# A change to a kernel

A Trainium2 kernel in raw Bass. Each change is traced through the code before it is run; then its result is given, and at the end why.

## The inputs

The reference program's inputs, by name, type and shape:

~~~text
L0_attn_hidden_states: float32 [8, 256, 256]
L0_attn_wq: float32 [256, 2048]
L0_attn_wk: float32 [256, 512]
L0_attn_wv: float32 [256, 512]
L0_attn_wo: float32 [2048, 256]
L0_attn_query_scale: float32 [128]
L0_attn_key_scale: float32 [128]
L0_ffn_Wg: float32 [8, 256, 256]
L0_ffn_Wu: float32 [8, 256, 256]
L0_ffn_Wd: float32 [8, 256, 256]
L0_ffn_Ga: float32 [2, 256, 64]
L0_ffn_Gb: float32 [2, 64, 256]
L0_ffn_Ua: float32 [2, 256, 64]
L0_ffn_Ub: float32 [2, 64, 256]
L0_ffn_Da: float32 [2, 256, 64]
L0_ffn_Db: float32 [2, 64, 256]
L0_ffn_Wr: float32 [256, 8]
L0_ffn_temperature: float32 [1]
L0_c: float32 [8, 256]
L0_wmod: float32 [256, 1536]
~~~

## The kernel

This version passes the check below. Parts that the changes do not touch are left out, as marked.

~~~python
from contextlib import ExitStack
import numpy as np
import concourse.bass as bass
from concourse import mybir
F32 = mybir.dt.float32
F32R = mybir.dt.float32r
ALU = mybir.AluOpType
ACT = mybir.ActivationFunctionType
AX_X = mybir.AxisListType.X
P = 128
B, S, E = 8, 256, 256
H, KV, D = 16, 4, 128
G = H // KV
WIN, CAP, EPS = 128, 50.0, 1e-6
LN_EPS = 1e-5
NE, F, R, NL = 8, 256, 64, 2
TT = S // P
KT = E // P
NT = B * TT
SLOTS = H // 2
QKV = (2 * KV + H) * D
# ... lines 22 to 26 left out
ORDER = (NL, NL + 1, *range(NL), *range(NL + 2, NE))
LOW = {e: n for e, n in enumerate(ORDER) if n < NL}
# ... lines 29 to 40 left out
RING = 4
SLOT_PROJ = [[(0, 8)], [(0, 9), (0, 10)], [(0, 11)], [(1, 0), (1, 1)], [(1, 2)], [(1, 3), (1, 4)], [(1, 5)], [(1, 6), (1, 7)]]
SLOT_TURN = [[(0, 5)], [(0, 6)], [(0, 7)], [(0, 8), (0, 9)], [(1, 0)], [(1, 1), (1, 2)], [(1, 3)], [(1, 4)]]
ALL = B * SLOTS
LAST = ALL + 1
# ... lines 46 to 51 left out
LATE = NT // 4 - 1
# ... lines 53 to 57 left out
NEXT = 4
# ... lines 59 to 64 left out
SLOT_ROUTE = {ROUTE_FROM[g] + at: [(g, n)] for g in range(LATE - 1) for n, at in enumerate((0, 2, 3, 5, 6, 7, 8, 9, 10, 11, 12, 13, 14))}
SLOT_ROUTE_EXP = {ROUTE_FROM[g] + at: (g, n) for g in range(LATE) for n, at in enumerate((1, 3 if g == LATE - 1 else 4))}
SLOT_ROUTE |= {ROUTE_FROM[LATE - 1] + at: [(LATE - 1, n) for n in pieces] for at, pieces in
               {0: (0,), 3: (1, 2), 5: (3, 4), 6: (5, 6), 7: (7, 8), 8: (9, 10), 9: (11, 12)}.items()}
LATE_ROUTE = {2 * NEXT + 3: [0], 2 * NEXT + 4: [1, 2], 2 * NEXT + 5: [3, 4], 2 * NEXT + 6: [5, 6, 7], 2 * NEXT + 7: [8, 9, 10, 11, 12]}
LATE_ROUTE_EXP = {NEXT + 2: 0, NEXT + 3: 1}
LOW_STEPS = {NEXT + 1: [0, 1], NEXT + 2: [2], NEXT + 4: [3], NEXT + 5: [4, 5]}
# ... lines 72 to 88 left out
def live(s):
    return 0 <= s < ALL
# ... lines 91 to 101 left out
def second(s, place):
    b, i = divmod(s, SLOTS)
    return b - 1 if i == place and 1 <= b < B else None
# ... lines 105 to 128 left out
def down_before(d):
    m, half = divmod(d, 2)
    return max((2 * w + half for w in range(m) if TILES[w][1] == TILES[m][1]), default=None)
def build(nc, a, out):
    ctx = ExitStack()
    at = [-(-nc.sbuf_base // 32) * 32]
    def place(name, shape, dt, offset):
        return nc.alloc_sbuf_tensor_at(name, shape, dt, offset=offset)
    def sb(name, shape, dt=F32):
        offset = at[0]
        at[0] += -(-4 * int(np.prod(shape[1:])) // 32) * 32
        return place(name, shape, dt, offset)
    def ps(name, shape):
        return ctx.enter_context(nc.psum_tensor(name, shape, F32))
    def sem(name):
        return ctx.enter_context(nc.semaphore(name))
    with ctx:
        x_all = sb("x_all", [P, NT, E])
# ... lines 147 to 178 left out
        wo_at = at[0]
        wo_hi = sb("wo_hi", [P, H, E], F32R)
        wo_lo = sb("wo_lo", [P, H, E], F32R)
        k_at = [0, 0]
        kT_hi, kT_lo, vaug = [None, None], [None, None], [None, None]
        for par in (1, 0):
            k_at[par] = at[0]
# ... lines 186 to 188 left out
        qT_at = at[0]
# ... lines 190 to 193 left out
        probs_at = at[0]
# ... lines 195 to 198 left out
        gates_a = sb("gates_a", [P, 2, E])
        xn = sb("xn", [P, TT, E])
        w_at = at[0]
        w_hi = sb("w_hi", [P, CHUNKS, KT, CHUNK], F32R)
        w_lo = sb("w_lo", [P, CHUNKS, KT, CHUNK], F32R)
        prod_at = at[0]
        prod = sb("prod", [P, 2, 2, 4, D])
        rows_at = at[0]
        rows = sb("rows", [P, RING, 4, D])
        sq_at = at[0]
        sq = sb("sq", [P, 2, 4, D])
        h_hi = sb("h_hi", [P, KT, S], F32R)
        h_lo = sb("h_lo", [P, KT, S], F32R)
        cs_at = at[0]
        cs = sb("cs", [P, TT, 2, D])
        at[0] += 4 * 2 * E
        raw_at = at[0]
        raw_e = sb("raw_e", [P, 2, 6, F])
        h2f_at = at[0]
        h2f = [sb(f"h2f{b}", [P, KT, S]) for b in range(4)]
        BLOCK, HALF = 4 * KT * CHUNK, 4 * 6 * F
        kprod = place("kprod", [P, 2, 4, D], F32, probs_at + 4 * 4 * S)
        raw_p = place("raw_p", [P, CHUNKS, KT, CHUNK], F32, wo_at)
        spare = place("spare", [P, 4, 2 * E], F32, h2f_at)
        h2f += [place(f"h2f{b}", [P, KT, S], F32, raw_at + HALF + (b - 4) * BLOCK // 2) for b in (4, 5)]
        h2f += [place("h2f6", [P, KT, S], F32, w_at + 4 * BLOCK + HALF), place("h2f7", [P, KT, S], F32, probs_at)]
        h2_hi = [place(f"h2_hi{n}", [P, KT, 2 * S], F32R, w_at + n * BLOCK) for n in range(4)]
        h2_lo = [place(f"h2_lo{n}", [P, KT, 2 * S], F32R, w_at + (CHUNKS + n) * BLOCK) for n in range(4)]
        we_hi = [place("we_hi0", [P, 6, F], F32R, k_at[0]), place("we_hi1", [P, 6, F], F32R, w_at + 4 * BLOCK)]
        we_lo = [place("we_lo0", [P, 6, F], F32R, k_at[0] + HALF), place("we_lo1", [P, 6, F], F32R, w_at + (CHUNKS + 4) * BLOCK)]
        silu = place("silu", [P, 2, 2 * S], F32, prod_at)
        mid = place("mid", [P, 2, 2 * S], F32, prod_at + 4 * 4 * S)
        mid_hi = place("mid_hi", [P, 2, 2, 2 * S], F32R, rows_at)
        mid_lo = place("mid_lo", [P, 2, 2, 2 * S], F32R, sq_at)
        acc = [place(f"acc{n}", [P, 4, E], F32, offset) for n, offset in enumerate((cs_at, qT_at, qT_at + 4 * 4 * E, k_at[1]))]
        r_gt = [place(f"r_gt{n}", [P, 4, NE, NE], F32, offset) for n, offset in enumerate((raw_at + 10240, h2f_at, probs_at + BLOCK))]
# ... lines 235 to 242 stand in the diff
            kind, n = LOADS[c]
            return raw_p[:, n] if kind == "w" else raw_o[:, n % RAW_RING]
        wmod_sb = x_all[:, TT:TT + 6 * KT, :].rearrange("p (k j) e -> p k (j e)", k=KT)
        grow, gabs, gsgn, gfin = (spare[0:B, n, :] for n in range(4))
        gates_dram = nc.dram_tensor("gate_rows_dram", (B, 2 * E), F32, kind="Internal").ap()
        ps_proj = ps("ps_proj", [P, 2, 512])
        ps_turn = ps("ps_turn", [P, 2, 512])
        ps_s = ps("ps_s", [P, 2, 512])
        ps_o = ps("ps_o", [P, 512])
        ps_y = ps("ps_y", [P, 512])
        ps_g = [ps_proj[:, 0, :], ps_s[:, 0, :]]
        ps_u = [ps_proj[:, 1, :], ps_s[:, 1, :]]
        ps_d = [ps_turn[:, 1, :], ps_o[:]]
        ps_last = [ps_turn[:, 1, 0:E], ps_y[:, 0:E], ps_o[:, 0:E], ps_s[:, 0, 0:E]]
        x_in = [sem("x_first"), sem("x_second"), sem("x_rest")]
        raw_in = [sem(f"raw_in{n}") for n in range(len(LOADS))]
        expert_in = [sem("expert_in0"), sem("expert_in1")]
        wmod_in = [sem("wmod_first"), sem("wmod_rest")]
        ident_in = sem("ident_in")
        zeroed = sem("zeroed")
        powers_in = sem("powers_in")
# ... lines 264 to 269 stand in the diff
        mod_rows = sem("mod_rows")
        mod_ready = sem("mod_ready")
        gate_rows = sem("gate_rows")
        gates_out = sem("gates_out")
        gates_in = [sem("gates_in0"), sem("gates_in1")]
        gates_b_in = sem("gates_b_in")
        c_in = sem("c_in")
        prologue_done = sem("prologue_done")
        w_first = sem("w_first")
        w_hi_done = sem("w_hi_done")
        w_lo_done = sem("w_lo_done")
        ln_dve = sem("ln_dve")
        veps_done = sem("veps_done")
        ln_rstd = sem("ln_rstd")
        ln_done = sem("ln_done")
        h_turned = sem("h_turned")
        h_mod = sem("h_mod")
        h_hi_done = sem("h_hi_done")
        h_split = sem("h_split")
        proj_ready = sem("proj_ready")
        head_square, head_rotated, head_rooted, head_eps, head_inverse, head_sum, head_q, head_k, head_knorm, head_turned, head_hi, head_lo = (
            sem(f"head_{v}") for v in ("square", "rotated", "rooted", "eps", "inverse", "sum", "q", "k", "knorm", "turned", "hi", "lo"))
        square_ready = sem("square_ready")
        rotated = sem("rotated")
        root_ready = sem("root_ready")
        eps_added = sem("eps_added")
        rnorm_ready = sem("rnorm_ready")
        rot_sum = sem("rot_sum")
        rows_ready = sem("rows_ready")
        rope_turned = sem("rope_turned")
        v_ready = sem("v_ready")
        k_hi = sem("k_hi")
        k_split = sem("k_split")
        q_hi = sem("q_hi")
        q_split = sem("q_split")
        scores_ready = sem("scores_ready")
# ... lines 306 to 314 left out
        y_ready = sem("y_ready")
# ... lines 316 to 337 left out
        we_hi_done = sem("we_hi_done")
        we_split = sem("we_split")
# ... lines 340 to 356 left out
        def _(sp):
            sp.dma_start(x_all[:, 0:TT, :], a["x"][:, 0:TT, :]).then_inc(x_in[0], 16)
            sp.dma_start(wmod_sb[:, :, 0:2 * E], a["wmod"][:, :, 0:2 * E]).then_inc(wmod_in[0], 16)
            def weights(c):
                kind, n = LOADS[c]
                sp.dma_start(raw_w(c), a["wqkv"][:, n] if kind == "w" else a["wo"][:, n]).then_inc(raw_in[c], 16)
            for c in range(2):
                weights(c)
            sp.dma_start(cs[:], a["cs"]).then_inc(cs_in, 16)
            for c in range(2, 4):
                weights(c)
            sp.dma_start(wmod_sb[:, :, 2 * E:], a["wmod"][:, :, 2 * E:]).then_inc(wmod_in[1], 16)
            for c in range(4, len(LOADS) - 1):
                weights(c)
            sp.wait_ge(mod_rows, 1)
            sp.dma_start(x_all[:, TT:2 * TT, :], a["x"][:, TT:2 * TT, :]).then_inc(x_in[1], 16)
            sp.dma_start(x_all[:, 2 * TT:NT, :], a["x"][:, 2 * TT:NT, :]).then_inc(x_in[2], 16)
            sp.dma_start(wr[:], a["wr"]).then_inc(small_in, 16)
            sp.dma_start(tri[:], a["tri"]).then_inc(small_in, 16)
            sp.dma_start(temp[:], a["temp"]).then_inc(small_in, 16)
            sp.wait_ge(w_lo_done, CHUNKS + 1)
            weights(len(LOADS) - 1)
            sp.wait_ge(gate_rows, 5)
            sp.dma_start(gates_dram, gfin).then_inc(gates_out, 16)
            sp.wait_ge(gates_out, 16)
            def gate(b):
                sp.dma_start(gates_a[:, b % 2, :], gates_dram[b, 0:E].unsqueeze(0).broadcast_to([P, E])).then_inc(gates_in[b % 2], 16)
            def expert(e):
                sp.dma_start(raw_e[:, e % 2], a["we"][:, e]).then_inc(expert_in[e % 2], 16)
            gate(0)
            gate(1)
            sp.wait_ge(w_lo_done, len(LOADS))
            expert(0)
            for b in range(2, B):
                sp.wait_ge(y_gated, b - 1)
                gate(b)
            sp.wait_ge(h2_split, 1 + max(BATCH_OF_H2.index(b) for b in (4, 5)))
            sp.wait_ge(router, 2 * STEPS)
            expert(1)
            sp.wait_ge(we_first, 2)
# ... lines 397 to 404 stand in the diff
                expert(e)
            for n in range(LATE):
                sp.wait_ge(final_add, 2 * n + 2)
                sp.dma_start(out[:, 4 * n:4 * n + 4, :], acc[n][:]).then_inc(out_done, 16)
            for at_t in range(4):
                sp.wait_ge(first_add, at_t + 1) if at_t < 2 else sp.wait_ge(last_add, at_t - 1)
                sp.dma_start(out[:, 4 * LATE + at_t, :], acc[LATE][:, at_t, :]).then_inc(out_done, 16)
            sp.wait_ge(out_done, 16 * (LATE + 4))
        @block.tensor
        def _(pe):
            def three(dst, hi, lo, w_h, w_l, first, last):
                pe.matmul(dst, hi, w_h, start=first, stop=False, skip_group_check=True)
                pe.matmul(dst, hi, w_l, start=False, stop=False, skip_group_check=True)
                return pe.matmul(dst, lo, w_h, start=False, stop=last, skip_group_check=True)
            def modulation_columns(dst, blocks):
                for j, block_of in enumerate(blocks):
                    for et in range(KT):
                        for k in range(KT):
                            at = block_of * E + et * P
                            mm = pe.matmul(dst[:, (2 * j + et) * B:(2 * j + et + 1) * B], wmod_sb[:, k, at:at + P],
                                           scT[:, k, :], start=(j == 0 and et == 0 and k == 0), stop=(k == KT - 1),
                                           skip_group_check=True)
                mm.then_inc(mod_cols, 1)
            def bank_free(n, bank):
                key = before(n, bank)
                if key is None:
                    return
                kind, *of = key
                if kind == "h":
                    pe.wait_ge(h_split, of[0] + 1)
                elif kind == "h2":
                    pe.wait_ge(h2_mod, 2 * of[0] + 2)
                elif kind == "l":
                    pe.wait_ge(logits_read, of[0] + 1)
# ... lines 439 to 446 left out
            def turn_h(b):
# ... lines 448 to 452 left out
                for k in range(KT):
                    for t in range(TT):
                        mm = pe.transpose(ps_turn[:, bank, k * S + t * P:k * S + (t + 1) * P], xn[:, t, k * P:(k + 1) * P], ident[:])
                mm.then_inc(h_turned, 1)
            def turn_rows(b, r):
# ... lines 458 to 460 left out
                for i in range(4):
                    mm = pe.transpose(ps_turn[:, bank, i * P:(i + 1) * P], rows[:, nth(b, r) % RING, i, :], ident[:])
                mm.then_inc(rope_turned, 1)
            def turn_head(r):
# ... lines 465 to 468 left out
                for i in range(4):
                    mm = pe.transpose(ps_turn[:, bank, i * P:(i + 1) * P], rows[:, r, i, :], ident[:])
                mm.then_inc(head_turned, 1)
            def turn_o(s):
# ... lines 473 to 475 left out
                for t in range(TT):
                    for h in range(2):
                        mm = pe.transpose(ps_turn[:, bank, (2 * t + h) * P:(2 * t + h + 1) * P], o_rows[:, t, h, :], ident[:])
                mm.then_inc(o_turned, 1)
            def project(b, p):
# ... lines 481 to 494 left out
                for k in range(KT):
                    mm = three(ps_proj[:, u % 2, :], h_hi[:, k, t * P:(t + 1) * P], h_lo[:, k, t * P:(t + 1) * P],
                               w_hi[:, c, k, :], w_lo[:, c, k, :], k == 0, k == KT - 1)
                mm.then_inc(proj_ready, 1)
            def scores(s):
# ... lines 500 to 509 left out
                for t in range(TT):
                    q = slice(2 * pair, 2 * pair + 2)
                    mm = three(ps_s[:, t, :], kT_hi[b % 2][:, t, g, :], kT_lo[b % 2][:, t, g, :],
                               qT_hi[g % 2][:, q, :].rearrange("p h s -> p (h s)"),
                               qT_lo[g % 2][:, q, :].rearrange("p h s -> p (h s)"), True, True)
                mm.then_inc(scores_ready, 1)
            def weighted(s, t):
# ... lines 517 to 524 left out
                for h in range(2):
                    for k in range(TT):
                        at = (2 * k + h) * S + t * P
                        mm = pe.matmul(ps_o[:, h * (D + 1):(h + 1) * (D + 1)], probs[:, s % 2, at:at + P],
                                       vaug[b % 2][:, k, i // 2, :], start=(h == 0 and k == 0), stop=(k == TT - 1),
                                       skip_group_check=True)
                mm.then_inc(pv_ready, 1)
            def out_proj(s):
# ... lines 533 to 538 left out
                for t in range(TT):
                    for h in range(2):
                        mm = three(ps_y[:, t * E:(t + 1) * E], oT_hi[:, t, h, :], oT_lo[:, t, h, :],
                                   wo_hi[:, 2 * pair + h, :], wo_lo[:, 2 * pair + h, :],
                                   pair == 0 and t == 0 and h == 0, pair == SLOTS - 1 and h == 1)
                if pair == SLOTS - 1:
                    mm.then_inc(y_ready, 1)
            def turn_h2(b):
# ... lines 547 to 549 left out
                for k in range(KT):
                    for t in range(TT):
                        mm = pe.transpose(ps_turn[:, bank, k * S + t * P:k * S + (t + 1) * P], xn[:, t, k * P:(k + 1) * P], ident[:])
                mm.then_inc(h2_turned, 1)
            def router_logits(b):
# ... lines 555 to 558 left out
                for t in range(TT):
                    for k in range(KT):
                        mm = pe.matmul(ps_turn[:, bank, t * NE:(t + 1) * NE], h2f[b][:, k, t * P:(t + 1) * P], wr[:, k, :],
                                       start=(t == 0 and k == 0), stop=(k == KT - 1), skip_group_check=True)
                mm.then_inc(logits_ready, 1)
            def up(g):
# ... lines 565 to 575 left out
                else:
                    pe.wait_ge(exp_done, ALL)
                for dst, w0 in ((ps_g[pair], 0), (ps_u[pair], 2)):
                    for k in range(KT):
                        mm = three(dst, we_hi[e % 2][:, w0 + k, f * P:(f + 1) * P], we_lo[e % 2][:, w0 + k, f * P:(f + 1) * P],
                                   h2_hi[n][:, k, :], h2_lo[n][:, k, :], k == 0, k == KT - 1)
                    mm.then_inc(gu_ready, 1)
            def down(d):
                m, half = divmod(d, 2)
                e, n = TILES[m]
                bank = down_bank(d)
                pe.wait_ge(we_split, 3 * e + 1)
                pe.wait_ge(mid_split, 2 * m + 2)
                if (was := last_with(down_bank, d)) is not None:
                    pe.wait_ge(acc_done, 2 * was + 2)
                elif bank == 0:
                    bank_free(len(TURN_LIST), 1)
                else:
                    pe.wait_ge(o_rows_ready, TT * ALL)
                for t in range(2):
                    at_t = slice((2 * half + t) * P, (2 * half + t + 1) * P)
                    dst = ps_d[bank][:, t * E:(t + 1) * E]
                    if m == len(TILES) - 1:
                        dst = ps_last[2 * half + t]
                        if (half, t) == (0, 1):
                            pe.wait_ge(we_added, 3 * NL)
                        if (half, t) == (1, 1):
                            pe.wait_ge(mid_done, d)
                    for f in range(2):
                        mm = three(dst, mid_hi[:, m % 2, f, at_t], mid_lo[:, m % 2, f, at_t],
                                   we_hi[e % 2][:, 4 + f, :], we_lo[e % 2][:, 4 + f, :],
                                   f == 0 and (t == 0 or m == len(TILES) - 1), f == 1)
                    if m == len(TILES) - 1:
                        mm.then_inc(last_ready, 1)
                if m < len(TILES) - 1:
                    mm.then_inc(down_ready, 1)
# ... lines 612 to 626 stand in the diff
                if live(s):
                    scores(s)
                if live(s - 2):
                    turn_o(s - 2)
                if live(s - 1):
                    weighted(s - 1, 0)
                for bb, p in units[:1]:
                    project(bb, p)
                for g in SLOT_UP.get(s, ())[:1]:
                    up(g)
                if live(s - 1):
                    weighted(s - 1, 1)
                for bb, r in turns[:ahead(s)]:
                    turn_rows(bb, r)
                for bb, p in units[1:]:
                    project(bb, p)
                for bb, r in turns[ahead(s):]:
                    turn_rows(bb, r)
                if turns_h(s):
                    turn_h(s // SLOTS + 1)
                if (b2 := second(s, 6)) is not None:
                    turn_h2(b2)
                if (b2 := second(s, 7)) is not None:
                    router_logits(b2)
                for d in SLOT_DOWN.get(s, ()):
                    down(d)
                if live(s - 2):
                    out_proj(s - 2)
                for g in SLOT_UP.get(s, ())[1:]:
                    up(g)
            def keep_busy(count):
                for _ in range(count):
                    pe.matmul(ps_s[:, 1, 0:P], probs[:, 0, 0:P], probs[:, 0, 0:P], start=True, stop=True, skip_group_check=True)
# ... lines 660 to 682 left out
            for j, block_of in enumerate((2, 5)):
                for k in range(KT):
                    mm = pe.matmul(ps_y[0:B, j * E:(j + 1) * E], scT[:, k, :],
                                   wmod_sb[:, k, block_of * E:(block_of + 1) * E],
                                   start=(j == 0 and k == 0), stop=(k == KT - 1), skip_group_check=True)
            mm.then_inc(mod_rows, 1)
            for s in range(1, LAST + 1):
                slot(s)
            for m in range(NEXT, len(TILES)):
                up(2 * m)
                if m == NEXT + 1:
# ... lines 694 to 696 left out
                if m == NEXT:
# ... lines 698 to 704 left out
        def _(act):
# ... lines 706 to 713 left out
            def split_w(c):
                kind, n = LOADS[c]
                dst = w_hi[:, n] if kind == "w" else wo_hi[:, 4 * n:4 * n + 4, :].rearrange("p (k h) e -> p k (h e)", k=KT)
# ... lines 717 to 719 left out
                act.activation(dst, raw_w(c), ACT.Copy).then_inc(w_hi_done, 1)
            def modulate(b):
                bank = bank_of(("h", b))
                act.wait_ge(h_turned, b + 1)
                for k in range(KT):
                    part_of = ps_turn[:, bank, k * S:(k + 1) * S]
# ... lines 726 to 742 left out
            def h_head(b):
# ... lines 744 to 746 left out
                act.activation(h_hi[:].rearrange("p k s -> p (k s)"), ps_turn[:, bank_of(("h", b)), :], ACT.Copy).then_inc(h_hi_done, 1)
            def square(b, p):
                u = NP * b + p
                act.wait_ge(proj_ready, u + 1)
                if unit(b, p)[0] == "v":
# ... lines 752 to 756 left out
                    act.activation(vaug[b % 2][:, t, :, 0:D], ps_proj[:, u % 2, :].rearrange("p (h d) -> p h d", h=KV),
                                   ACT.Copy).then_inc(v_ready, 1)
# ... lines 759 to 774 left out
            def head_rounded(r):
                kind, g, t = HEAD_TURN[r]
                src = ps_turn[:, bank_of(("r", 0, r)), :].rearrange("p (h q) -> p h q", h=4)
                act.wait_ge(head_turned, r + 1)
                if kind == "k":
                    act.wait_ge(prologue_done, 1)
                    act.activation(kT_hi[0][:, t], src, ACT.Copy, scale=kcol[:, 0:1]).then_inc(head_hi, 1)
                else:
                    act.activation(qT_hi[0][:, :, t * P:(t + 1) * P], src, ACT.Copy).then_inc(head_hi, 1)
            def k_head(b, r):
                bank = bank_of(("r", b, r))
                act.wait_ge(rope_turned, nth(b, r) + 1)
                if b >= 2:
                    act.wait_ge(scores_ready, SLOTS * (b - 1))
                act.activation(kT_hi[b % 2][:, r], ps_turn[:, bank, :].rearrange("p (h q) -> p h q", h=KV), ACT.Copy,
                               scale=kcol[:, 0:1]).then_inc(k_hi, 1)
            def q_head(b, r):
# ... lines 792 to 794 left out
                if (group := 4 * b + g) >= 2:
                    act.wait_ge(scores_ready, 2 * group - 2)
                act.activation(qT_hi[g % 2][:, :, t * P:(t + 1) * P], ps_turn[:, bank, :].rearrange("p (h q) -> p h q", h=4),
                               ACT.Copy).then_inc(q_hi, 1)
# ... lines 799 to 803 left out
            def soft(s):
                b, i = divmod(s, SLOTS)
                act.wait_ge(scores_ready, s + 1)
# ... lines 807 to 818 left out
            def o_head(s):
                bank = bank_of(("o", s))
                act.wait_ge(o_turned, s + 1)
                act.activation(oT_hi[:].rearrange("p t h q -> p (t h q)"), ps_turn[:, bank, :], ACT.Copy).then_inc(o_hi, 1)
            def modulate2(b):
# ... lines 824 to 827 left out
                for k in range(KT):
                    act.activation(h2f[b][:, k, :], ps_turn[:, bank, k * S:(k + 1) * S], ACT.Identity,
                                   bias=modc[:, b, 4 + k:5 + k], scale=modc[:, b, 6 + k:7 + k]).then_inc(h2_mod, 1)
            def h2_head(b):
                act.wait_ge(h2_mod, 2 * b + 2)
                act.wait_ge(proj_ready, NP * (B - 1) + H2_AFTER[b // 2])
                act.activation(h2_hi[b // 2][:, :, b % 2 * S:(b % 2 + 1) * S], h2f[b][:], ACT.Copy).then_inc(h2_hi_done, 1)
            def split_e(e, m3):
                sl = slice(2 * m3, 2 * m3 + 2)
                if e in LOW:
                    act.wait_ge(we_added, 3 * LOW[e] + m3 + 1)
                else:
                    act.wait_ge(expert_in[e % 2], 16 * (e // 2 + 1))
                if e == 0:
                    act.wait_ge(pv_ready, TT * SLOTS * (B - 1))
                elif e == 1:
                    act.wait_ge(proj_ready, NP * B)
                elif m3 < 2:
                    act.wait_ge(gu_ready, 4 * LAST_OF[e - 2] + 4)
                else:
                    act.wait_ge(down_ready, 2 * LAST_OF[e - 2] + 2)
                act.activation(we_hi[e % 2][:, sl, :], raw_e[:, e % 2, sl, :], ACT.Copy).then_inc(we_hi_done, 1)
            def gate_of(g):
                f, pair = g % 2, up_pair(g)
                act.wait_ge(gu_ready, 2 * g + 1)
                if g >= 2:
                    act.wait_ge(mid_done, g - 1)
                if g < SMOOTH:
                    act.activation(silu[:, f, :], ps_g[pair], ACT.Tanh, scale=0.5).then_inc(silu_done, 1)
                else:
                    act.activation(silu[:, f, :], ps_g[pair], ACT.Silu).then_inc(silu_done, 1)
            def mid_head(g):
                m, f = divmod(g, 2)
                act.wait_ge(mid_done, g + 1)
# ... lines 862 to 867 stand in the diff
                    act.activation(r_b[:], r_a[:], ACT.Exp, scale=-1.0).then_inc(router_act, 1)
                else:
                    act.wait_ge(router, STEPS * g + 8)
                    act.activation(r_w[:], r_c[:], ACT.Exp, scale=-1.0 / 0.1).then_inc(router_act, 1)
                    act.activation(r_fb[:], r_c[:], ACT.Exp, scale=-1.0 / 0.3).then_inc(router_act, 1)
            def slot(s):
                units, turns = units_of(s), turns_of(s)
                if live(s):
                    soft(s)
                if live(s - 2):
                    o_head(s - 2)
                if live(s):
                    expo(s)
                for bb, p in units[:1]:
                    square(bb, p)
                for bb, r in turns[:ahead(s)]:
                    turned(bb, r)
                for bb, p in units[1:]:
                    square(bb, p)
                for bb, r in turns[ahead(s):]:
                    turned(bb, r)
                for g in SLOT_UP.get(s, ())[:1]:
                    gate_of(g)
                if s == 2 or s % SLOTS == 1 and 1 < s < ALL - SLOTS:
                    norm_rows(s // SLOTS + 1)
                if (b2 := second(s, 4)) is not None:
                    second_rows(b2)
                if turns_h(s):
                    modulate(s // SLOTS + 1)
                    h_head(s // SLOTS + 1)
                if (b2 := second(s, 6)) is not None:
                    modulate2(b2)
                for b2 in SLOT_H2.get(s, ()):
                    h2_head(b2)
                for e, m3 in SLOT_EXPERT.get(s, ()):
                    split_e(e, m3)
# ... lines 904 to 913 left out
            def columns(n, src):
                cols = src[:, 0:4 * B].rearrange("p (j b) -> p b j", b=B)
                act.wait_ge(mod_cols, n + 1)
                act.activation(modc[:, :, 4 * n:4 * n + 2], cols[:, :, 0:2], ACT.Copy).then_inc(mod_ready, 1)
                act.activation(modc[:, :, 4 * n + 2:4 * n + 4], cols[:, :, 2:4], ACT.Copy, bias=1.0).then_inc(mod_ready, 1)
# ... lines 919 to 923 left out
            split_w(2)
            head_squares(0)
            head_squares(1)
            split_w(3)
            head_squares(2)
            head_rounded(0)
            head_squares(3)
            head_rounded(1)
            square(0, HEAD)
            head_rounded(2)
            head_rounded(3)
            square(0, HEAD + 1)
            columns(1, ps_o[:])
            split_w(4)
            soft(0)
            square(0, HEAD + 2)
            expo(0)
            square(0, HEAD + 3)
            split_w(5)
            act.wait_ge(mod_rows, 1)
            act.activation(grow, ps_y[0:B, :], ACT.Copy).then_inc(gate_rows, 1)
            for s in range(1, LAST + 1):
                slot(s)
            for m in range(NEXT, len(TILES)):
                gate_of(2 * m)
                if m in LATE_ROUTE_EXP:
                    route(LATE, LATE_ROUTE_EXP[m])
                if m == NEXT:
                    second_rows(B - 1)
                if m == NEXT + 1:
                    h2_head(B - 1)
                gate_of(2 * m + 1)
                mid_head(2 * m)
# ... lines 957 to 962 stand in the diff
        def _(dve):
            def norm_stats(b):
                dve.wait_ge(x_in[min(b, 2)], 16)
                if b:
                    dve.wait_ge(ln_rstd, b)
                for t in range(TT):
                    dve.bn_stats(stats[:, t, :], x_all[:, TT * b + t, :]).then_inc(ln_dve, 1)
                dve.wait_ge(ln_dve, 4 * b + 2)
                if b:
                    dve.wait_ge(ln_done, 2 * b)
                for t in range(TT):
                    dve.bn_aggr(mv[:, t, :], stats[:, t, :]).then_inc(ln_dve, 1)
            def first_rows():
                dve.wait_ge(ln_rstd, 1)
                for t in range(TT):
                    dve.tensor_scalar(xn[:, t, :], x_all[:, t, :], mv[:, t, 0:1], rstd[:, t:t + 1],
                                      ALU.subtract, ALU.mult).then_inc(ln_done, 1)
            def head_w(c):
                kind, n = LOADS[c]
                dve.wait_ge(raw_in[c], 16)
                dve.tensor_copy(w_hi[:, n], raw_w(c)).then_inc(w_first, 1)
            def split_w(c):
                kind, n = LOADS[c]
                lo, hi = (w_lo[:, n], w_hi[:, n]) if kind == "w" else (
                    v[:, 4 * n:4 * n + 4, :].rearrange("p (k h) e -> p k (h e)", k=KT) for v in (wo_lo, wo_hi))
                dve.wait_ge(w_hi_done, c) if c else dve.wait_ge(w_first, 1)
                dve.tensor_tensor(lo, raw_w(c), hi, ALU.subtract).then_inc(w_lo_done, 1)
            def h_tail(b):
                dve.wait_ge(h_hi_done, b + 1)
                dve.tensor_tensor(h_lo[:].rearrange("p k s -> p (k s)"), ps_turn[:, bank_of(("h", b)), :],
                                  h_hi[:].rearrange("p k s -> p (k s)"), ALU.subtract).then_inc(h_split, 1)
            def head_rotate(p):
                kind, g, t = unit(0, p)
                src = ps_proj[:, p % 2, :].rearrange("p (h d) -> p h d", h=4).unsqueeze(1).broadcast_to([P, 2, 4, D])
                dst = kprod[:] if kind == "k" else prod[:, t]
# ... lines 998 to 1005 left out
                dve.tensor_tensor(dst, src, cs[:, t].unsqueeze(2).broadcast_to([P, 2, 4, D]), ALU.mult).then_inc(head_rotated, 1)
# ... lines 1007 to 1017 left out
            def head_rest(r):
                kind, g, t = HEAD_TURN[r]
                src = ps_turn[:, bank_of(("r", 0, r)), :].rearrange("p (h q) -> p h q", h=4)
                dve.wait_ge(head_hi, r + 1)
                if kind == "k":
                    dve.scalar_tensor_tensor(kT_lo[0][:, t], src, kcol[:, 0:1], kT_hi[0][:, t], ALU.mult, ALU.subtract).then_inc(head_lo, 1)
                else:
                    q = slice(t * P, (t + 1) * P)
                    dve.tensor_tensor(qT_lo[0][:, :, q], src, qT_hi[0][:, :, q], ALU.subtract).then_inc(head_lo, 1)
# ... lines 1027 to 1049 left out
            def turned_tail(b, r):
                kind, g, t = rot(b, r)
                bank = bank_of(("r", b, r))
                src = ps_turn[:, bank, :].rearrange("p (h q) -> p h q", h=4)
                if kind == "k":
                    dve.wait_ge(k_hi, nth_k(b, r) + 1)
                    dve.scalar_tensor_tensor(kT_lo[b % 2][:, r], src, kcol[:, 0:1], kT_hi[b % 2][:, r],
                                             ALU.mult, ALU.subtract).then_inc(k_split, 1)
                else:
                    q = slice(t * P, (t + 1) * P)
                    dve.wait_ge(q_hi, nth_q(b, r) + 1)
                    dve.tensor_tensor(qT_lo[g % 2][:, :, q], src, qT_hi[g % 2][:, :, q], ALU.subtract).then_inc(q_split, 1)
# ... lines 1062 to 1070 left out
            def o_tail(s):
                bank = bank_of(("o", s))
                dve.wait_ge(o_hi, s + 1)
                dve.tensor_tensor(oT_lo[:].rearrange("p t h q -> p (t h q)"), ps_turn[:, bank, :],
                                  oT_hi[:].rearrange("p t h q -> p (t h q)"), ALU.subtract).then_inc(o_split, 1)
            def residual(b):
                dve.wait_ge(gates_in[b % 2], 16 * (b // 2 + 1))
                dve.wait_ge(y_ready, b + 1)
                ga = gates_a[:, b % 2, :].unsqueeze(1).broadcast_to([P, TT, E])
                y, xb = ps_y[:].rearrange("p (t e) -> p t e", t=TT), x_all[:, TT * b:TT * b + TT, :]
# ... lines 1081 to 1101 left out
            def read_logits(b):
                bank = bank_of(("l", b))
                dve.wait_ge(logits_ready, b + 1)
                dve.tensor_copy(r_log[:, TT * b:TT * b + TT, :],
                                ps_turn[:, bank, 0:TT * NE].rearrange("p (t e) -> p t e", e=NE)).then_inc(logits_read, 1)
            def h2_tail(b):
                cols = slice(b % 2 * S, (b % 2 + 1) * S)
                dve.wait_ge(h2_hi_done, 1 + BATCH_OF_H2.index(b))
                dve.tensor_tensor(h2_lo[b // 2][:, :, cols], h2f[b][:], h2_hi[b // 2][:, :, cols], ALU.subtract).then_inc(h2_split, 1)
            def fold(i):
                low, m3 = divmod(i, 3)
                e = [of for of, n in LOW.items() if n == low][0]
                sl = slice(2 * m3, 2 * m3 + 2)
                dve.wait_ge(expert_in[e % 2], 16 * (e // 2 + 1))
                dve.wait_ge(low_ready, i + 1)
                dve.tensor_tensor(raw_e[:, e % 2, sl, :], (ps_y[:], ps_turn[:, 0, :])[i % 2].rearrange("p (k f) -> p k f", k=2),
                                  raw_e[:, e % 2, sl, :], ALU.add).then_inc(we_added, 1)
            def split_first(m3):
                sl = slice(2 * m3, 2 * m3 + 2)
                dve.wait_ge(we_hi_done, m3 + 1)
                dve.tensor_tensor(we_lo[0][:, sl, :], raw_e[:, 0, sl, :], we_hi[0][:, sl, :], ALU.subtract).then_inc(we_first, 1)
# ... lines 1123 to 1134 left out
            def mid_tail(g):
                m, f = divmod(g, 2)
                dve.wait_ge(mid_hi_done, g + 1)
                if g < SMOOTH:
                    dve.scalar_tensor_tensor(mid_lo[:, m % 2, f, :], mid[:, f, :], 0.5, mid_hi[:, m % 2, f, :],
                                             ALU.mult, ALU.subtract).then_inc(mid_split, 1)
                else:
                    dve.tensor_tensor(mid_lo[:, m % 2, f, :], mid[:, f, :], mid_hi[:, m % 2, f, :], ALU.subtract).then_inc(mid_split, 1)
            def accumulate(d):
                m, half = divmod(d, 2)
# ... lines 1145 to 1149 left out
                if e == NE - 1 and n == LATE:
                    dve.wait_ge(base_done, 2 * n + half + 1)
                if e == NE - 1 and 2 <= 2 * n + half < 2 * LATE:
                    dve.wait_ge(final_add, 2 * n + half - 1)
                for t in range(2):
                    at_t = 2 * half + t
                    w = r_wf[:, 4 * n + at_t, e:e + 1]
                    src = ps_d[bank][:, t * E:(t + 1) * E]
                    if e == NE - 1:
                        if m == len(TILES) - 1:
                            src = ps_last[2 * half + t]
                            dve.wait_ge(last_ready, 2 * half + t + 1)
                        dst = part_last[:, at_t, :] if n == LATE else part[:, half, t, :]
                        dve.scalar_tensor_tensor(dst, src, w, gates_b[:, 2 * n + half, :], ALU.mult, ALU.mult).then_inc(acc_done, 1)
                        if n == LATE and half == 1:
                            dve.wait_ge(acc_done, 2 * d + t + 1)
                            dve.tensor_tensor(acc[n][:, at_t, :], acc[n][:, at_t, :], dst, ALU.add).then_inc(last_add, 1)
# ... lines 1167 to 1314 left out
            for m in range(NEXT, len(TILES)):
# ... lines 1316 to 1321 left out
                if m == NEXT + 1:
                    h2_tail(B - 1)
                    read_logits(B - 1)
                if m == NEXT + 3:
# ... lines 1326 to 1331 left out
                if m != NEXT + 3:
# ... lines 1333 to 1337 left out
        def _(pool):
# ... lines 1339 to 1352 left out
            def inv_std2(b):
                of = slice(TT * b, TT * b + TT)
# ... lines 1355 to 1408 left out
            def apply_mask(s):
                cross = [probs[:, s % 2, at:at + 2 * S].rearrange("p (h q) -> p h q", h=2) for at in (0, 2 * S)]
# ... lines 1411 to 1416 left out
            def split_e(e, m3):
                sl = slice(2 * m3, 2 * m3 + 2)
                pool.wait_ge(we_hi_done, 3 * e + m3 + 1)
                pool.tensor_tensor(we_lo[e % 2][:, sl, :], raw_e[:, e % 2, sl, :], we_hi[e % 2][:, sl, :],
                                   ALU.subtract).then_inc(we_split, 1)
            def last_part(n):
                for half in range(2):
                    d = 2 * (len(TILES) - 4 + n) + half
                    sl = slice(2 * half, 2 * half + 2)
                    pool.wait_ge(acc_done, 2 * d + 2)
                    pool.wait_ge(base_done, 2 * n + half + 1)
                    pool.tensor_tensor(acc[n][:, sl, :], acc[n][:, sl, :], part[:, half], ALU.add).then_inc(final_add, 1)
            def rest_of_output(n):
# ... lines 1430 to 1432 left out
                for half in range(2):
                    sl = slice(2 * half, 2 * half + 2)
                    gb = gates_b[:, 2 * n + half, :].unsqueeze(1).broadcast_to([P, TT, E])
                    pool.tensor_tensor(acc[n][:, sl, :], acc[n][:, sl, :], gb, ALU.mult).then_inc(base_mul, 1)
                    pool.wait_ge(base_mul, 2 * n + half + 1)
                    pool.tensor_tensor(acc[n][:, sl, :], acc[n][:, sl, :], x_all[:, 4 * n + 2 * half:4 * n + 2 * half + 2, :],
                                       ALU.add).then_inc(base_done, 1)
            def slot(s, pending):
                b, i = divmod(s, SLOTS)
                units = units_of(s)
                if i == 1 and 0 < b < B - 1:
                    inv_std(b + 1)
                if (b2 := second(s, 4)) is not None:
                    inv_std2(b2)
                for bb, p in pending:
                    unit_rows(bb, p)
                if live(s) and s:
                    apply_mask(s)
                if s == 2:
                    inv_std(1)
                for bb, p in units[:1]:
                    norm_of(bb, p)
                    unit_rows(bb, p)
                if s == 0:
                    apply_mask(0)
                for bb, p in units[1:]:
                    norm_of(bb, p)
                for e, m3 in SLOT_EXPERT.get(s, ()):
                    if (e, m3) not in ((0, 0), (0, 1)):
                        split_e(e, m3)
                return units[1:]
            pool.memset(probs[:, 0, 0:P], 0.0).then_inc(zeroed, 1)
            zero = pool.to_reg(0.0)
            pool.wait_ge(powers_in, 16)
            inv_std(0)
            for t in range(TT):
                head_queries(t)
            for p in range(TT, HEAD):
                head_norm(p)
            pending = []
# ... lines 1473 to 1478 stand in the diff
            for n in range(LATE):
                rest_of_output(n)
            rest_of_output(LATE)
            for n in range(LATE):
                last_part(n)
            for at_t in range(2):
                pool.wait_ge(acc_done, 2 * (2 * len(TILES) - 2) + at_t + 1)
                pool.tensor_tensor(acc[LATE][:, at_t, :], acc[LATE][:, at_t, :], part_last[:, at_t, :], ALU.add).then_inc(first_add, 1)
def tables():
    half = D // 2
    inv_freq = (np.float32(1.0) / np.float32(10000.0) ** (np.arange(half, dtype=np.float32) / np.float32(half))).astype(np.float32)
    ang = np.outer(np.arange(S, dtype=np.float32), inv_freq).astype(np.float32)
    ang = np.concatenate([ang, ang], axis=-1)
    cos, sin = np.cos(ang).astype(np.float32), np.sin(ang).astype(np.float32)
    sin[:, half:] *= -1.0
    powers = np.empty((P, 16 + TT), np.float32)
    powers[:, :4], powers[:, 4:8], powers[:, 8:12], powers[:, 12:16], powers[:, 16:] = 0.5, -0.5, LN_EPS, EPS, -1.0
    number = np.array(ORDER)
    tri = np.ascontiguousarray(np.broadcast_to((number[None, :] < number[:, None]).astype(np.float32), (P, NE, NE)))
    return {
        "cs": np.ascontiguousarray(np.stack([cos, sin], axis=1).reshape(TT, P, 2, D).transpose(1, 0, 2, 3)),
        "powers": powers, "tri": tri, "ident": np.eye(P, dtype=np.float32),
    }
def kernel(**inputs):
    import concourse.bacc as _bacc
    from concourse.bass_utils import run_bass_kernel_spmd as _run
    v = {k.removeprefix("L0_"): np.asarray(x) for k, x in inputs.items()}
    def tiles(m, width):
        return m.reshape(-1, P, width).transpose(1, 0, 2)
    wq, wk, wv = v["attn_wq"], v["attn_wk"], v["attn_wv"]
    blocks = {WK: wk, WV: wv}
    for g, c in enumerate(WQ):
        blocks[c] = wq[:, g * CHUNK:(g + 1) * CHUNK]
    arrays = {
        "x": tiles(v["attn_hidden_states"].reshape(B * S, E), E),
        "wqkv": np.stack([tiles(blocks[c], CHUNK) for c in range(CHUNKS)], axis=1),
        "wo": tiles(v["attn_wo"], E).reshape(P, 4, KT, 2 * E),
        "wmod": tiles(v["wmod"], 6 * E),
        "cT": tiles(np.ascontiguousarray(v["c"].T), B),
        "qks": np.stack([v["attn_query_scale"], v["attn_key_scale"]], axis=1),
        "we": np.concatenate([v[f"ffn_{n}"][list(ORDER)].reshape(NE, KT, P, F).transpose(2, 0, 1, 3) for n in ("Wg", "Wu", "Wd")], axis=2),
        "lowA": np.stack([v[f"ffn_{n}"].transpose(2, 0, 1) for n in ("Ga", "Ua", "Da")], axis=2),
        "lowB": np.stack([v[f"ffn_{n}"].transpose(1, 0, 2) for n in ("Gb", "Ub", "Db")], axis=2),
# ... lines 1522 to 1528 left out
    out = nc.dram_tensor("out", (P, NT, E), F32, kind="ExternalOutput").ap()
    build(nc, aps, out)
    r = _run(nc, [arrays], core_ids=[0])
    return np.asarray(r.results[0]["out"]).transpose(1, 0, 2).reshape(B, S, E)
~~~

## The check

Each version is built for the chip and then run in the instruction-level simulator with its race detector on. The run must end, and the outputs must be finite and agree with the reference within bounds. A version can fail by a data race, a semaphore race, a deadlock, NaN or inf, wrong values, a read of memory that it has not written, or a refusal by the build. The simulator fills memory that was never written with NaN and refuses most reads of bytes that still belong to an earlier tile. The race detector takes semaphore waits and drains, with what follows from them, as order. Queue order serves between TensorE's matmuls and transposes, except in the row-tile case below; on another engine it does not order a compute instruction's write after an earlier compute instruction's read, whatever the distance. It also counts as data races, when nothing orders them, two engines on one PSUM bank and 32-partition quadrant, reads included; two matmuls from different row tiles of one tiling mode into one bank and quadrant; and two Pool instructions in which different Q7 cores both read or both write the same 16 partitions, the cores being counted from each operand's start partition. A wait on an engine's compute instruction covers its earlier compute instructions. Most reads of SBUF or PSUM bytes last written under another tensor's name are refused, padding included.

## Change 1, to the kernel above

~~~diff
--- before.py
+++ after.py
@@ -235,8 +235,11 @@
         r_eq = [place(f"r_eq{n}", [P, 4, NE, NE], F32, offset + 1024) for n, offset in enumerate((raw_at + 10240, h2f_at, probs_at + BLOCK))]
         part = place("part", [P, 2, TT, E], F32, k_at[1] + 4 * 4 * E)
         part_last = place("part_last", [P, 4, E], F32, k_at[1] + 4 * 4 * E + 4 * 2 * TT * E)
-        lowA = place("lowA", [R, NL, 3, E], F32, wo_at)
-        lowB = place("lowB", [R, NL, 3, E], F32, wo_at + 4 * NL * 3 * E)
+        lowA = place("lowA", [P, NL, 3, E], F32, wo_at)
+        lowB = place("lowB", [P, NL, 3, E], F32, wo_at + 4 * NL * 3 * E)
+        lowA_both = place("lowA_both", [P, NL, 3, E], F32R, qT_at + 2 * 4 * 4 * E)
+        lowB_hi = place("lowB_hi", [P, NL, 3, E], F32R, wo_at + 4 * H * E + 4 * B * E)
+        lowB_lo = place("lowB_lo", [P, NL, 3, E], F32R, wo_at + 4 * NL * 3 * E)
         gates_b = place("gates_b", [P, B, E], F32, wo_at + 4 * H * E)
         raw_o = raw_e[:].rearrange("p a m f -> p (a m f)").rearrange("p (r k n) -> p r k n", r=RAW_RING, k=KT)
         def raw_w(c):
@@ -264,6 +267,8 @@
         cs_in = sem("cs_in")
         qks_in = sem("qks_in")
         low_in = sem("low_in")
+        low_rounded = sem("low_rounded")
+        low_split = sem("low_split")
         out_done = sem("out_done")
         silu_c = sem("silu_c")
         mod_cols = sem("mod_cols")
@@ -397,8 +402,9 @@
             sp.wait_ge(we_split, 1)
             expert(2)
             sp.wait_ge(y_ready, B)
-            sp.dma_start(lowA[:], a["lowA"]).then_inc(low_in, 16)
-            sp.dma_start(lowB[:], a["lowB"]).then_inc(low_in, 16)
+            for half in (slice(0, R), slice(R, P)):
+                sp.dma_start(lowA[half], a["lowA"]).then_inc(low_in, 16)
+                sp.dma_start(lowB[half], a["lowB"]).then_inc(low_in, 16)
             sp.dma_start(gates_b[:], gates_dram[:, E:2 * E].unsqueeze(0).broadcast_to([P, B, E])).then_inc(gates_b_in, 16)
             for e in range(3, NE):
                 sp.wait_ge(we_split, 3 * (e - 1) - 2)
@@ -612,15 +618,16 @@
             def low_rank(i):
                 e, m3 = divmod(i, 3)
                 if i == 0:
-                    pe.wait_ge(low_in, 32)
                     pe.wait_ge(x_updated, B)
                 elif i == 1:
                     bank_free(len(TURN_LIST), 0)
                 else:
                     pe.wait_ge(we_added, i - 1)
+                pe.wait_ge(low_split, 2 * e + 2)
                 for k in range(KT):
-                    mm = pe.matmul((ps_y[:], ps_turn[:, 0, :])[i % 2][:, k * F:(k + 1) * F], lowA[:, e, m3, k * P:(k + 1) * P],
-                                   lowB[:, e, m3, :], start=(k == 0), stop=True, skip_group_check=True)
+                    dst, at = (ps_y[:], ps_turn[:, 0, :])[i % 2][:, k * F:(k + 1) * F], slice(k * P, (k + 1) * P)
+                    pe.matmul(dst, lowA_both[:, e, m3, at], lowB_hi[:, e, m3, :], start=(k == 0), stop=False, skip_group_check=True)
+                    mm = pe.matmul(dst, lowA_both[0:R, e, m3, at], lowB_lo[0:R, e, m3, :], start=False, stop=True, skip_group_check=True)
                 mm.then_inc(low_ready, 1)
             def slot(s):
                 units, turns = units_of(s), turns_of(s)
@@ -862,6 +869,13 @@
                 if m >= 2:
                     act.wait_ge(down_ready, 2 * m - 2)
                 act.activation(mid_hi[:, m % 2, f, :], mid[:, f, :], ACT.Copy, scale=0.5 if g < SMOOTH else 1.0).then_inc(mid_hi_done, 1)
+            def low_round(e):
+                act.wait_ge(low_in, 64)
+                if e == 0:
+                    act.wait_ge(scores_ready, ALL)
+                    act.wait_ge(y_ready, B)
+                act.activation(lowA_both[:, e], lowA[:, e], ACT.Copy).then_inc(low_rounded, 1)
+                act.activation(lowB_hi[:, e], lowB[:, e], ACT.Copy).then_inc(low_rounded, 1)
             def route(g, stage):
                 if stage == 0:
                     act.wait_ge(router, STEPS * g + 2)
@@ -957,6 +971,9 @@
                 mid_head(2 * m + 1)
                 if m == NEXT:
                     modulate2(B - 1)
+                    low_round(0)
+                if m == NEXT + 1:
+                    low_round(1)
                 for e, m3 in EXPERT_STEPS.get(m, ()):
                     split_e(e, m3)
         @block.vector
@@ -1473,6 +1490,12 @@
             for s in range(LAST + 1):
                 pending = slot(s, pending)
             inv_std2(B - 1)
+            for e in range(NL):
+                pool.wait_ge(low_rounded, 2 * e + 2)
+                pool.tensor_tensor(lowA_both[R:P, e], lowA[R:P, e], lowA_both[R:P, e], ALU.subtract).then_inc(low_split, 1)
+                pool.wait_ge(low_split, 2 * e + 1)
+                pool.tensor_tensor(lowB_lo[0:R, e], lowB[0:R, e], lowB_hi[0:R, e], ALU.subtract).then_inc(low_split, 1)
+                pool.wait_ge(low_split, 2 * e + 2)
             for m in range(NEXT, len(TILES)):
                 for e, m3 in EXPERT_STEPS.get(m, ()):
                     split_e(e, m3)
~~~

### Trace

1. The diff, in order.
 - Placement: `lowA` and `lowB` grow from R to P partitions. New names are `lowA_both` (at qT_at + 8192), `lowB_hi` (at wo_at + 24576) and `lowB_lo` (at wo_at + 6144, the offset of `lowB`), all F32R.
 - New semaphores `low_rounded` and `low_split`.
 - SP: four DMAs instead of two, so `low_in` ends at 64.
 - PE `low_rank`: the `low_in` wait goes, a `low_split` wait comes, and each k has two F32R matmuls into ps_y or ps_turn bank 0.
 - ACT: `low_round(e)`, called at m=4 and m=5.
 - Pool: subtractions on partitions 64:128 and 0:64, with waits, placed after `inv_std2(B - 1)`.

2. Bytes at wo_at. wo_hi spans 0..16384 and wo_lo 16384..32768. Each low tensor takes 2*3*256*4 = 6144. `lowA` is 0..6144, `lowB` and `lowB_lo` are 6144..12288, `gates_b` is 16384..24576 and `lowB_hi` is 24576..30720. The only overlap among live tensors is `lowB` with `lowB_lo`. Is the older wo_lo data still being read when ACT writes `lowB_hi`? `act.wait_ge(y_ready, B)` follows the last out_proj matmul of the last batch, and matmuls complete in program order. The SP DMAs also come after `sp.wait_ge(y_ready, B)`.

3. Bytes at qT_at. acc1 is 0..4096, acc2 is 4096..8192 and `lowA_both` is 8192..14336. The qT declarations are left out, but the [P,4,S] views of hi and lo in two copies come to 4*4096 = 16384, which contains the range. The last reader is `scores(63)`, and `act.wait_ge(scores_ready, ALL)` covers it. The DVE and ACT writers of qT precede that PE read through the splits. No printed placement uses qT_at + 8192.

4. DMA. The host gives `lowA` and `lowB` as [64, 2, 3, 256]. `lowA[0:64]` and `lowA[64:128]` each match that shape, and likewise for `lowB`. Four times 16 is 64, and `act.wait_ge(low_in, 64)` takes the full total, so the shared counter cannot be met early.

5. Does writing `lowB_lo` over `lowB` destroy data still needed? For e=0, ACT reads `lowB[:, 0]` and increments `low_rounded` to 2. Pool waits for 2, then writes columns of e=0 on partitions 0:64, reading the same elements in the same instruction. ACT's later `low_round(1)` reads only e=1 columns, and Pool touches those only after `low_rounded` reaches 4. PE reads `lowB_lo[0:R]`, just the half written under that name. The upper half is never read as `lowB_lo`.

6. Arithmetic. Partitions 0:64 of `lowA_both` hold Ahi. Partitions 64:128 hold A minus round(A), that is Alo. `lowB_hi` holds Bhi on both halves, so the K=128 matmul gives Ahi*Bhi + Alo*Bhi. The K=64 matmul adds Ahi*Blo. Start is set only at k=0 on the first matmul. It clears the bank's written bits; at k=1 the columns 256..511 have clear bits, so the first matmul overwrites and the second adds, as the Trainium skill's PSUM page states. The K=64 matmuls all start at partition 0, so no second row tile of that mode writes the bank. Operands are F32R on both sides, with 256 moving columns and 128 output partitions.

7. Pool cores. The instruction on 64:128 has core 0 at partitions 64..79, while a full-width Pool instruction has core 4 there. Is it ordered with its neighbours?
 - Before, e=0: the neighbour is `inv_std2(B - 1)`, whose lines are left out. ACT runs `second_rows(B - 1)` at m=4, whose rows need that result, and then `modulate2(B - 1)` and `low_round(0)`. `low_rounded` at 2 therefore follows Pool's earlier work, as far as the printed structure shows.
 - Between: `pool.wait_ge(low_split, 1)` precedes the 0:64 instruction and `low_split` 2 precedes e=1. For e=1 the values are 3 and 4.
 - After: the wait for 4 precedes any `split_e`.
 The 0:64 instruction has cores on their native partitions. Both inputs of each instruction start together and are in SBUF, which Pool may access.

8. PE waits. i=0..2 waits `low_split` 2; i=3..5 waits 4. The counter is raised only by Pool in series, so 2 means e=0 is finished. ACT's halves are covered through `low_rounded`. The removed `low_in` wait guarded reads of `lowA` and `lowB` that PE no longer makes. Waits for `x_updated`, the turn bank and `we_added` remain, so reuse of ps_y and ps_turn bank 0 is unchanged.

9. Can the new waits form a cycle?
 - SP reaches the low DMAs after `we_first` 2, `we_split` 1 and `y_ready` 8. The first two concern expert 0, whose tiles are already used in the slots, and the third comes from out_proj in slot 65. None needs ACT past m=4.
 - ACT at m=4 runs `second_rows`, `mid_head(9)` and `modulate2(7)`, then `low_round(0)`. PE's `turn_h2(7)` is needed; PE first meets `low_rank` at m=5 by LOW_STEPS, assuming that table drives it.
 - Pool then waits for `low_rounded` 4, which comes at the end of ACT m=5, after `mid_head(11)`. That needs `down_ready` 8 and the gate results of tile 5. Would any of these need a Pool split from EXPERT_STEPS at m=4? That table and TILES are left out. Experts 0 and 1 are the only ones whose buffers need no release by an earlier expert. Besides its load, expert 1 waits only for `proj_ready`, full by about slot 59, so its splits should fit in SLOT_EXPERT. Expert 2 needs folds that start at m=5, and ACT's `low_round(1)` precedes its own EXPERT_STEPS at m=5.
 - PE at m=5 needs `low_split` 2, which Pool raises before it blocks on 4. `low_rank(3)` comes at m=8. No cycle appears in the printed lines.

10. NaN and names. `lowA[:, e]` and `lowB[:, e]` are read on all 128 partitions, and both halves are loaded. `lowA_both` and `lowB_hi` are fully written by ACT before Pool or PE reads them.

11. Weighing. The residual risk is Pool's stall until ACT m=5, which could be a deadlock if a left-out table puts an expert 1 split at m=4. Next comes the core order against `inv_std2`. The riskiest new access is Pool's `lowA_both[R:P, e]` instruction, closed by `pool.wait_ge(low_rounded, 2 * e + 2)` and the two `low_split` waits. The forecast is a pass.

Verdict before the run: it passes the check (chance of passing: 80 in 100).

### Result

The version passed the check. It also gave the right result on a Trainium2 chip.

## Why change 1 passed

A near version failed with a data race:

~~~text
RaceCondition: Serialization hazard (Pool instruction with Q7 core 0 reading SBUF partitions 64-79 then Pool instruction with Q7 core 4 reading SBUF partitions 64-79): the earlier instruction is Pool instruction #505 and engine Pool is only synchronized with Pool instructions through #504 when the current instruction issues; two Q7 cores both reading, or both writing, the same 16 SBUF partitions at the same time can corrupt data and hang the Pool engine (seen on trn2 hardware). Make the Pool engine wait for the earlier instruction's completion before it issues the current one.
Earlier instruction:
[cut]
~~~

From that version to this one:

~~~diff
--- before.py
+++ after.py
@@ -1494,5 +1494,7 @@
                 pool.wait_ge(low_rounded, 2 * e + 2)
                 pool.tensor_tensor(lowA_both[R:P, e], lowA[R:P, e], lowA_both[R:P, e], ALU.subtract).then_inc(low_split, 1)
+                pool.wait_ge(low_split, 2 * e + 1)
                 pool.tensor_tensor(lowB_lo[0:R, e], lowB[0:R, e], lowB_hi[0:R, e], ALU.subtract).then_inc(low_split, 1)
+                pool.wait_ge(low_split, 2 * e + 2)
             for m in range(NEXT, len(TILES)):
                 for e, m3 in EXPERT_STEPS.get(m, ()):
~~~

The likeliest break is Pool's pair of half-height subtractions, which address partitions 64:128 and 0:64. Cores are counted from the operand's start partition, so in `lowA_both[R:P, e]` core 0 reads partitions 64-79. A 128-partition `split_e` has core 4 there. Pool queue order keeps no two cores apart; the Trainium skill's GPSIMD page says consecutive Pool instructions are no barrier. The exact rule, two cores both reading the same 16 partitions, comes from the check and the message.

The near version lacked both `low_split` waits on Pool. Its message has core 0 at 64-79 in instruction #505, then core 4, with Pool synchronized only through #504. The earlier one is likely the e=1 `lowA_both[R:P, e]` subtraction and the later one likely `split_e`; the message as printed names neither. The 0:64 subtraction cannot be the later one, since its cores 0 to 3 read partitions 0 to 63.

Here `pool.wait_ge(low_split, 2 * e + 2)` makes Pool wait for both subtractions of that e, so 4 is reached before the loop that calls `split_e`. A wait on a compute instruction covers the earlier compute instructions of the same engine, so that line alone would cover the 64:128 one. `pool.wait_ge(low_split, 2 * e + 1)` also orders it. Either wait alone was not run.

The trace in hindsight. The forecast was right. Step 7 decided it: it placed core 0 at 64..79, set core 4 of a full-width instruction against it, and closed the later side with "the wait for 4 precedes any `split_e`". The order against `inv_std2(B - 1)` in step 7 and the absence of a cycle in step 9 rested on left-out lines, `EXPERT_STEPS` and `TILES` among them. The pass settles both for the checker. The qT declarations in step 3 were also unseen, and the pass shows no race there. The chip run gave the right result once, which does not by itself prove the order.

To carry over. When a Pool compute instruction is added on an operand that does not start at partition 0, map its cores from that start and check that a wait or an explicit drain on Pool covers its completion before a neighbour in which another core touches the same 16 partitions in the same way, both reading or both writing.
